# A change to a kernel

A Trainium2 kernel in Tile for eight cores. Each change is traced through the code before it is run; then its result is given, and at the end why.

## The inputs

From the reference program:

~~~python
kernel_name = 'mk_decoder_preln_d1_seqx_r4_b06325'
~~~

The reference program's inputs, by name, type and shape, before any split over the cores:

~~~text
x: bfloat16 [2, 512, 1024]
ctx_4096: bfloat16 [2, 1024, 1024]
L0_attn_Wq: bfloat16 [1024, 1024]
L0_attn_Wk: bfloat16 [1024, 1024]
L0_attn_Wv: bfloat16 [1024, 1024]
L0_attn_Wo: bfloat16 [1024, 1024]
L0_xattn_x1_scale: bfloat16 [1]
L0_xattn_x1_zp: bfloat16 [1]
L0_xattn_x2_scale: bfloat16 [1]
L0_xattn_x2_zp: bfloat16 [1]
L0_ffn_gate_w: bfloat16 [2752, 1024]
L0_ffn_up_w: bfloat16 [2752, 1024]
L0_ffn_down_w: bfloat16 [1024, 2752]
L0_ffn_gate_a: bfloat16 [16, 1024]
L0_ffn_gate_b: bfloat16 [2752, 16]
L0_ffn_up_a: bfloat16 [16, 1024]
L0_ffn_up_b: bfloat16 [2752, 16]
L0_ffn_down_a: bfloat16 [16, 2752]
L0_ffn_down_b: bfloat16 [1024, 16]
~~~

## The kernel

This version passes the check below.

~~~python
import math
import numpy as np
import concourse.bass as bass
import concourse.tile as tile
from concourse import mybir
F32 = mybir.dt.float32
BF = mybir.dt.bfloat16
U8 = mybir.dt.uint8
ALU = mybir.AluOpType
ACTF = mybir.ActivationFunctionType
AX = mybir.AxisListType
GROUPS = [list(range(8))]
EPS = 1e-5
SCALE = 1.0 / math.sqrt(32.0)
HT = [(128 * t, 128) for t in range(9)] + [(1152, 96), (1248, 128)]
def input_shard_spec():
    hg = ("core_b", "hbm")
    return {
        "x": ("core_a", None, None),
        "ctx_4096": ("core_a", None, None),
        "L0_attn_Wq": (hg, None),
        "L0_attn_Wk": (hg, None),
        "L0_attn_Wv": (hg, None),
        "L0_ffn_gate_w": ("hbm", None),
        "L0_ffn_up_w": ("hbm", None),
        "L0_ffn_down_w": (None, "hbm"),
        "L0_ffn_gate_b": ("hbm", None),
        "L0_ffn_up_b": ("hbm", None),
        "L0_ffn_down_a": (None, "hbm"),
    }
def _tables():
    inv = 1.0 / 10000.0 ** (np.arange(0, 32, 2, dtype=np.float64) / 32)
    fr = np.arange(512, dtype=np.float64)[:, None] * inv[None, :]
    emb = np.concatenate([fr, fr], axis=-1)
    cos = np.tile(np.cos(emb).T, (4, 1)).astype(np.float32)
    sin = np.tile(np.sin(emb).T, (4, 1)).astype(np.float32)
    rotT = np.zeros((128, 128), np.float32)
    for h in range(4):
        for j in range(16):
            rotT[32 * h + 16 + j, 32 * h + j] = -1.0
            rotT[32 * h + j, 32 * h + 16 + j] = 1.0
    return np.concatenate([cos, sin, rotT, np.eye(128, dtype=np.float32)], axis=1)
def kernel(tc, ins, outs):
    nc = tc.nc
    out = outs[0]
    x, ctx = ins["x"], ins["ctx_4096"]
    table = nc.inline_tensor(_tables(), name="tables")
    pid_sp = nc.sync.partition_id()
    pid_v = nc.vector.partition_id()
    with (
        tc.sbuf_pool(name="keep", bufs=1) as keep,
        tc.sbuf_pool(name="small", bufs=1) as small,
    ):
        woT = keep.tile([128, 8, 1024], BF, name="woT")
        cq = keep.tile([128, 8, 1024], BF, name="cq")
        gT = keep.tile([128, 8, 1376], BF, name="gT")
        uT = keep.tile([128, 8, 1376], BF, name="uT")
        dT = keep.tile([128, 11, 1024], BF, name="dT")
        aT = keep.tile([128, 8, 64], BF, name="aT")
        daT = keep.tile([128, 11, 16], BF, name="daT")
        bT = keep.tile([48, 1408], BF, name="bT")
        dbT = keep.tile([16, 1024], BF, name="dbT")
        tabs = keep.tile([128, 1280], F32, name="tabs")
        ident = keep.tile([128, 128], BF, name="ident")
        rotT = keep.tile([128, 128], BF, name="rotT")
        ones = keep.tile([128, 32], BF, name="ones")
        epst = keep.tile([128, 1], F32, name="epst")
        xown = keep.tile([128, 1024], BF, name="xown")
        qsc = keep.tile([128, 4], F32, name="qsc")
        qscb = keep.tile([128, 4], BF, name="qscb")
        att = tc.sbuf_pool(name="att", bufs=1)
        with (
            att as ap,
            tc.psum_pool(name="ps1", bufs=2) as ps,
            tc.psum_pool(name="psacc", bufs=1) as psacc,
        ):
            xr = ap.tile([128, 4, 1024], BF, name="xr")
            xn = ap.tile([128, 4, 1024], BF, name="xn")
            xnT = ap.tile([128, 8, 512], BF, name="xnT")
            wT = {n: ap.tile([128, 8, 256], BF, name="w" + n) for n in "qkv"}
            for t in range(4):
                nc.sync.dma_start(out=xr[:, t, :], in_=x[0, 128 * t : 128 * t + 128, :])
            nc.scalar.dma_start(out=tabs[:], in_=table[:, :])
            for n, lo in (("q", 0), ("k", 0), ("v", None), ("q", 128), ("k", 128)):
                w = ins["L0_attn_W" + n]
                if lo is None:
                    nc.sync.dma_start_transpose(out=wT[n][:], in_=w[:, :])
                else:
                    nc.sync.dma_start_transpose(
                        out=wT[n][:, :, lo : lo + 128], in_=w[lo : lo + 128, :]
                    )
            nc.sync.dma_start(out=xown[:], in_=x[0, bass.ds((pid_sp % 4) * 128, 128), :])
            for i, n in enumerate(("x1_scale", "x1_zp", "x2_scale", "x2_zp")):
                nc.scalar.dma_start(
                    out=qscb[:, i : i + 1],
                    in_=ins["L0_xattn_" + n][None, :].broadcast_to([128, 1]),
                )
            gbn = ap.tile([128, 11, 48], BF, name="gbn")
            dbn = ap.tile([128, 8, 16], BF, name="dbn")
            nc.gpsimd.memset(gbn[:], 0.0)
            nc.gpsimd.memset(aT[:], 0.0)
            for off, n in ((0, "gate"), (32, "up")):
                b = ins[f"L0_ffn_{n}_b"]
                nc.scalar.dma_start(
                    out=gbn[:, 0:9, off : off + 16],
                    in_=b[0:1152, :].rearrange("(t p) r -> p t r", p=128),
                )
                nc.scalar.dma_start(out=gbn[0:96, 9, off : off + 16], in_=b[1152:1248, :])
                nc.scalar.dma_start(out=gbn[:, 10, off : off + 16], in_=b[1248:1376, :])
            nc.scalar.dma_start(
                out=dbn[:], in_=ins["L0_ffn_down_b"].rearrange("(t p) r -> p t r", p=128)
            )
            nc.sync.dma_start_transpose(out=woT[:], in_=ins["L0_attn_Wo"][:, :])
            cr = ap.tile([128, 8, 1024], BF, name="cr")
            for t in range(4):
                nc.sync.dma_start(
                    out=cr[:, 2 * t : 2 * t + 2, :],
                    in_=ctx[0, 256 * t : 256 * t + 256, :].rearrange("(c p) f -> p c f", p=128),
                )
            nc.vector.memset(ones[:], 1.0)
            nc.vector.memset(epst[:], EPS)
            nc.vector.tensor_copy(rotT[:], tabs[:, 1024:1152])
            nc.vector.tensor_copy(ident[:], tabs[:, 1152:1280])
            cos, sin = tabs[:, 0:512], tabs[:, 512:1024]
            st = ap.tile([128, 4, 2, 6], F32, name="st")
            mv = ap.tile([128, 4, 2], F32, name="mv")
            rs = ap.tile([128, 4], F32, name="rs")
            for t in range(4):
                for c in range(2):
                    nc.vector.bn_stats(st[:, t, c, :], xr[:, t, 512 * c : 512 * c + 512])
                nc.vector.bn_aggr(mv[:, t, :], st[:, t, :, :])
                nc.scalar.activation(rs[:, t : t + 1], mv[:, t, 1:2], ACTF.Ln, bias=epst[:])
                nc.scalar.activation(rs[:, t : t + 1], rs[:, t : t + 1], ACTF.Exp, scale=-0.5)
                nc.vector.tensor_scalar(
                    xn[:, t, :], xr[:, t, :], mv[:, t, 0:1], rs[:, t : t + 1],
                    op0=ALU.subtract, op1=ALU.mult,
                )
                tp = ps.tile([128, 8, 128], BF, name="tp", tag="a")
                for k in range(8):
                    nc.tensor.transpose(tp[:, k, :], xn[:, t, 128 * k : 128 * k + 128], ident[:])
                if t % 2 == 0:
                    nc.scalar.copy(xnT[:, :, 128 * t : 128 * t + 128], tp[:])
                else:
                    nc.vector.tensor_copy(xnT[:, :, 128 * t : 128 * t + 128], tp[:])
            qk = {}
            v = ap.tile([128, 4, 256], BF, name="v")
            def proj(n, g):
                p = ps.tile([128, 512], F32, name="pqk", tag="a")
                for k in range(8):
                    nc.tensor.matmul(
                        p[:], lhsT=wT[n][:, k, 128 * g : 128 * g + 128], rhs=xnT[:, k, :],
                        start=(k == 0), stop=(k == 7),
                    )
                raw = ap.tile([128, 512], BF, name="raw", bufs=2)
                nc.scalar.copy(raw[:], p[:])
                r = ps.tile([128, 512], F32, name="prot", tag="a")
                nc.tensor.matmul(r[:], lhsT=rotT[:], rhs=raw[:], start=True, stop=True)
                t1 = ap.tile([128, 512], BF, name="t1", bufs=2)
                t2 = ap.tile([128, 512], BF, name="t2", bufs=2)
                nc.vector.tensor_tensor(t1[:], p[:], cos, op=ALU.mult)
                nc.vector.tensor_tensor(t2[:], r[:], sin, op=ALU.mult)
                o = ap.tile([128, 512], BF, name=f"o{n}{g}")
                nc.vector.tensor_tensor(o[:], t1[:], t2[:], op=ALU.add)
                qk[n, g] = o
            proj("q", 0)
            proj("k", 0)
            for t in range(4):
                p = ps.tile([128, 256], F32, name="pv", tag="a")
                for k in range(8):
                    nc.tensor.matmul(
                        p[:], lhsT=xnT[:, k, 128 * t : 128 * t + 128], rhs=wT["v"][:, k, :],
                        start=(k == 0), stop=(k == 7),
                    )
                nc.vector.tensor_copy(v[:, t, :], p[:])
            proj("q", 1)
            proj("k", 1)
            send = keep.tile([128, 8, 2, 128], BF, name="send")
            for g in range(2):
                av = psacc.tile([128, 512], F32, name="av")
                den = psacc.tile([128, 512], F32, name="den")
                for kc in range(4):
                    es = ap.tile([128, 4, 512], BF, name="es", bufs=2)
                    for half in range(2):
                        s = ps.tile([128, 2, 512], F32, name="s", tag="s")
                        for j in range(2):
                            h = 2 * half + j
                            nc.tensor.matmul(
                                s[:, j, :],
                                lhsT=qk["k", g][32 * h : 32 * h + 32, 128 * kc : 128 * kc + 128],
                                rhs=qk["q", g][32 * h : 32 * h + 32, :],
                                start=True, stop=True,
                            )
                        nc.scalar.activation(
                            es[:, 2 * half : 2 * half + 2, :], s[:], ACTF.Exp, scale=SCALE
                        )
                    for h in range(4):
                        nc.tensor.matmul(
                            av[32 * h : 32 * h + 32, :],
                            lhsT=v[:, kc, 128 * g + 32 * h : 128 * g + 32 * h + 32],
                            rhs=es[:, h, :], start=(kc == 0), stop=(kc == 3),
                        )
                    for h in range(4):
                        nc.tensor.matmul(
                            den[32 * h : 32 * h + 32, :], lhsT=ones[:, 0:32],
                            rhs=es[:, h, :], start=(kc == 0), stop=(kc == 3),
                        )
                rden = ap.tile([128, 512], F32, name="rden", bufs=2)
                nc.scalar.activation(rden[:], den[:], ACTF.Ln)
                nc.scalar.activation(rden[:], rden[:], ACTF.Exp, scale=-1.0)
                for b in range(2):
                    nc.vector.tensor_tensor(
                        send[:, 4 * b : 4 * b + 4, g, :],
                        av[:].rearrange("p (s t) -> p s t", s=4),
                        rden[:].rearrange("p (s t) -> p s t", s=4), op=ALU.mult,
                    )
            for t, (lo, n) in enumerate(HT):
                p = ps.tile([48, 128], BF, name="pb", tag="a")
                nc.tensor.transpose(p[:, 0:n], gbn[0:n, t, :], ident[0:n, 0:n])
                nc.vector.tensor_copy(bT[:, lo : lo + n], p[:, 0:n])
            p = ps.tile([16, 8, 128], BF, name="pdb", tag="a")
            for t in range(8):
                nc.tensor.transpose(p[:, t, :], dbn[:, t, :], ident[:])
            nc.vector.tensor_copy(dbT[:], p[:].rearrange("p t f -> p (t f)"))
            nc.vector.tensor_copy(qsc[:], qscb[:])
            inv = keep.tile([128, 2], F32, name="inv")
            nc.vector.reciprocal(inv[:, 0:1], qsc[:, 0:1])
            nc.vector.reciprocal(inv[:, 1:2], qsc[:, 2:3])
            nz = keep.tile([128, 2], F32, name="nz")
            nc.vector.tensor_scalar(nz[:, 0:1], qsc[:, 1:2], -1.0, None, op0=ALU.mult)
            nc.vector.tensor_scalar(nz[:, 1:2], qsc[:, 3:4], -1.0, None, op0=ALU.mult)
            ss = keep.tile([128, 1], F32, name="ss")
            nc.vector.tensor_tensor(ss[:], qsc[:, 0:1], qsc[:, 2:3], op=ALU.mult)
            for t in range(8):
                u = ap.tile([128, 1024], U8, name="cu", bufs=2)
                nc.gpsimd.tensor_scalar(u[:], cr[:, t, :], inv[:, 1:2], qsc[:, 3:4], op0=ALU.mult, op1=ALU.add)
                nc.gpsimd.tensor_scalar(cq[:, t, :], u[:], 1.0, nz[:, 1:2], op0=ALU.mult, op1=ALU.add)
        with (
            tc.sbuf_pool(name="mid", bufs=1) as mp,
            tc.psum_pool(name="ps2", bufs=2) as ps,
        ):
            recv = keep.tile([128, 8, 256], BF, name="recv")
            with tc.collective(replica_groups=GROUPS, shared_outs=[recv[:]], sems=1) as cc:
                (sem,) = cc.sems
                n = cc.remote_dma_broadcast_einops(
                    recv[:], send[:].rearrange("p s g t -> p s (g t)"), remote_sem=sem,
                    rearrange="R p S f -> S p R f",
                )
                cc.wait_inc(sem, n, acquire=[recv[:]])
            at = mp.tile([128, 1024], BF, name="at")
            nc.vector.tensor_copy(
                at[:], recv[:].rearrange("p r f -> p (r f)")[:, bass.ds((pid_v // 4) * 1024, 1024)]
            )
            gw, uw, dw = (ins[f"L0_ffn_{n}_w"] for n in ("gate", "up", "down"))
            nc.sync.dma_start_transpose(out=aT[:, :, 0:16], in_=ins["L0_ffn_gate_a"][:, :])
            nc.sync.dma_start_transpose(out=aT[:, :, 32:48], in_=ins["L0_ffn_up_a"][:, :])
            for lo, hi in ((0, 384), (384, 768), (768, 1152), (1152, 1376)):
                nc.sync.dma_start_transpose(out=gT[:, :, lo:hi], in_=gw[lo:hi, :])
                nc.sync.dma_start_transpose(out=uT[:, :, lo:hi], in_=uw[lo:hi, :])
            nc.sync.dma_start_transpose(out=daT[:, 0:10, :], in_=ins["L0_ffn_down_a"][:, 0:1280])
            nc.sync.dma_start_transpose(out=daT[:, 10:11, :], in_=ins["L0_ffn_down_a"][:, 1248:1376])
            nc.sync.dma_start_transpose(out=dT[:, 0:10, :], in_=dw[:, 0:1280])
            nc.sync.dma_start_transpose(out=dT[:, 10:11, :], in_=dw[:, 1248:1376])
            x1 = mp.tile([128, 1024], F32, name="x1")
            x2 = mp.tile([128, 1024], F32, name="x2")
            st2 = mp.tile([128, 2, 2, 6], F32, name="st2")
            mv2 = mp.tile([128, 2, 2], F32, name="mv2")
            rs2 = mp.tile([128, 2], F32, name="rs2")
            def norm(i, src):
                for c in range(2):
                    nc.vector.bn_stats(st2[:, i, c, :], src[:, 512 * c : 512 * c + 512])
                nc.vector.bn_aggr(mv2[:, i, :], st2[:, i, :, :])
                nc.scalar.activation(rs2[:, i : i + 1], mv2[:, i, 1:2], ACTF.Ln, bias=epst[:])
                nc.scalar.activation(rs2[:, i : i + 1], rs2[:, i : i + 1], ACTF.Exp, scale=-0.5)
            for c in range(2):
                p = ps.tile([128, 512], F32, name="pm", tag="a")
                for k in range(8):
                    nc.tensor.matmul(
                        p[:], lhsT=at[:, 128 * k : 128 * k + 128], rhs=woT[:, k, 512 * c : 512 * c + 512],
                        start=(k == 0), stop=(k == 7),
                    )
                nc.vector.tensor_tensor(
                    x1[:, 512 * c : 512 * c + 512], p[:], xown[:, 512 * c : 512 * c + 512], op=ALU.add
                )
            norm(0, x1)
            q1 = mp.tile([128, 1024], BF, name="q1")
            rsi = mp.tile([128, 1], F32, name="rsi")
            nc.vector.tensor_tensor(rsi[:], rs2[:, 0:1], inv[:, 0:1], op=ALU.mult)
            bi = mp.tile([128, 1], F32, name="bi")
            nc.vector.scalar_tensor_tensor(
                bi[:], mv2[:, 0, 0:1], rsi[:], qsc[:, 1:2], op0=ALU.mult, op1=ALU.subtract
            )
            nc.vector.tensor_scalar(bi[:], bi[:], -1.0, None, op0=ALU.mult)
            f = mp.tile([128, 1024], U8, name="f")
            nc.vector.tensor_scalar(f[:], x1[:], rsi[:], bi[:], op0=ALU.mult, op1=ALU.add)
            nc.vector.tensor_scalar(q1[:], f[:], 1.0, nz[:, 0:1], op0=ALU.mult, op1=ALU.add)
            def transposed(src, dst):
                p = ps.tile([128, 8, 128], BF, name="ptr", tag="a")
                for k in range(8):
                    nc.tensor.transpose(p[:, k, :], src[:, 128 * k : 128 * k + 128], ident[:])
                nc.vector.tensor_copy(dst, p[:])
            q1T = mp.tile([128, 8, 128], BF, name="q1T")
            transposed(q1, q1T[:])
            for c in range(2):
                p = ps.tile([128, 512], F32, name="pm", tag="a")
                for k in range(8):
                    nc.tensor.matmul(
                        p[:], lhsT=q1T[:, k, :], rhs=cq[:, k, 512 * c : 512 * c + 512],
                        start=(k == 0), stop=(k == 7),
                    )
                nc.vector.scalar_tensor_tensor(
                    x2[:, 512 * c : 512 * c + 512], p[:], ss[:], x1[:, 512 * c : 512 * c + 512],
                    op0=ALU.mult, op1=ALU.add,
                )
            norm(1, x2)
            h = mp.tile([128, 1024], BF, name="h")
            nc.vector.tensor_scalar(
                h[:], x2[:], mv2[:, 1, 0:1], rs2[:, 1:2], op0=ALU.subtract, op1=ALU.mult
            )
            hT = mp.tile([128, 8, 128], BF, name="hT")
            transposed(h, hT[:])
            hall = mp.tile([128, 8, 1024], BF, name="hall")
            with tc.collective(replica_groups=GROUPS, shared_outs=[hall[:]], sems=1) as cc:
                (sem,) = cc.sems
                n = cc.remote_dma_broadcast_einops(
                    hall[:], hT[:].rearrange("p k t -> p (k t)"), remote_sem=sem, repeat="R p f -> S p R f",
                )
                cc.wait_inc(sem, n, acquire=[hall[:]])
            mate = (pid_v // 2) * 2 + (1 - (pid_v % 2))
            hT2 = mp.tile([128, 8, 128], BF, name="hT2")
            nc.vector.tensor_copy(
                hT2[:].rearrange("p k t -> p (k t)"),
                hall[:].rearrange("p r f -> p (r f)")[:, bass.ds(mate * 1024, 1024)],
            )
            def gate_up(hx, name):
                hid = mp.tile([128, 11, 128], BF, name="hid" + name)
                tp = ps.tile([48, 128], F32, name="tlp", tag="a")
                for k in range(8):
                    nc.tensor.matmul(tp[:], lhsT=aT[:, k, 0:48], rhs=hx[:, k, :], start=(k == 0), stop=(k == 7))
                tl = mp.tile([48, 128], BF, name="tl" + name)
                nc.vector.tensor_copy(tl[:], tp[:])
                for t0 in range(0, 11, 4):
                    tiles = HT[t0 : t0 + 4]
                    gp = ps.tile([128, 4, 128], F32, name="gp", tag="g")
                    up = ps.tile([128, 4, 128], F32, name="up", tag="u")
                    for i, (lo, m) in enumerate(tiles):
                        for w, p, r0 in ((gT, gp, 0), (uT, up, 32)):
                            for k in range(8):
                                nc.tensor.matmul(
                                    p[0:m, i, :], lhsT=w[:, k, lo : lo + m], rhs=hx[:, k, :],
                                    start=(k == 0), stop=False,
                                )
                            nc.tensor.matmul(
                                p[0:m, i, :], lhsT=bT[r0 : r0 + 16, lo : lo + m], rhs=tl[r0 : r0 + 16, :],
                                start=False, stop=True,
                            )
                    sg = mp.tile([128, 4, 128], F32, name="sg", bufs=2)
                    full = [(0, len(tiles), 128)] if t0 < 8 else [(0, 1, 128), (1, 2, 96), (2, 3, 128)]
                    for a, b, m in full:
                        nc.scalar.activation(sg[0:m, a:b, :], gp[0:m, a:b, :], ACTF.Silu)
                        nc.vector.tensor_tensor(
                            hid[0:m, t0 + a : t0 + b, :], up[0:m, a:b, :], sg[0:m, a:b, :], op=ALU.mult
                        )
                return hid
            hid_o = gate_up(hT, "o")
            hid_m = gate_up(hT2, "m")
            def down(hid, name):
                tp = ps.tile([16, 128], F32, name="dlp", tag="a")
                for t, (lo, m) in enumerate(HT):
                    nc.tensor.matmul(tp[:], lhsT=daT[0:m, t, :], rhs=hid[0:m, t, :], start=(t == 0), stop=(t == 10))
                dl = mp.tile([16, 128], BF, name="dl" + name)
                nc.vector.tensor_copy(dl[:], tp[:])
                res = []
                for c in range(2):
                    p = ps.tile([128, 512], F32, name="pd", tag="u" if name == "m" else "g")
                    for t, (lo, m) in enumerate(HT):
                        nc.tensor.matmul(
                            p[:], lhsT=hid[0:m, t, :], rhs=dT[0:m, t, 512 * c : 512 * c + 512],
                            start=(t == 0), stop=False,
                        )
                    nc.tensor.matmul(
                        p[:], lhsT=dl[:], rhs=dbT[:, 512 * c : 512 * c + 512], start=False, stop=True
                    )
                    res.append(p)
                return res
            part = mp.tile([128, 1024], BF, name="part")
            for c, p in enumerate(down(hid_m, "m")):
                nc.scalar.copy(part[:, 512 * c : 512 * c + 512], p[:])
            pall = mp.tile([128, 8, 1024], BF, name="pall")
            y = mp.tile([128, 1024], BF, name="y")
            yall = mp.tile([128, 8, 1024], BF, name="yall")
            with tc.collective(replica_groups=GROUPS, shared_outs=[pall[:], yall[:]], sems=2) as cc:
                s1, s2 = cc.sems
                n = cc.remote_dma_broadcast_einops(
                    pall[:], part[:], remote_sem=s1, repeat="R p f -> S p R f",
                )
                cc.wait_inc(s1, n, acquire=[pall[:]])
                for c, p in enumerate(down(hid_o, "o")):
                    sl = slice(512 * c, 512 * c + 512)
                    nc.vector.tensor_tensor(x2[:, sl], p[:], x2[:, sl], op=ALU.add)
                    nc.vector.tensor_tensor(
                        y[:, sl], x2[:, sl],
                        pall[:].rearrange("p r f -> p (r f)")[:, bass.ds(mate * 1024 + 512 * c, 512)],
                        op=ALU.add,
                    )
                n = cc.remote_dma_broadcast_einops(
                    yall[:], y[:], remote_sem=s2, repeat="R p f -> S p R f",
                )
                cc.wait_inc(s2, n, acquire=[yall[:]])
            nc.sync.dma_start(
                out=out.rearrange("b (s p) f -> p (b s) f", p=128), in_=yall[:]
            )
~~~

## The check

Each version is built for the chip and then run in the instruction-level simulator with its race detector on. The run must end, and the outputs must be finite and agree with the reference within bounds. A version can fail by a data race, a semaphore race, a deadlock, NaN or inf, wrong values, a read of memory that it has not written, or a refusal by the build. The simulator fills memory that was never written with NaN and refuses most reads of bytes that still belong to an earlier tile. Tile gives a tile its slot at its first write; tiles of one tag take their slots in the order in which the code first writes them, while other ready work may be reordered; a deadlock over slots is found when the kernel is built. The race detector takes semaphore waits and drains, with what follows from them, as order. Queue order serves between TensorE's matmuls and transposes, except in the row-tile case below; on another engine it does not order a compute instruction's write after an earlier compute instruction's read, whatever the distance. It also counts as data races, when nothing orders them, two engines on one PSUM bank and 32-partition quadrant, reads included; two matmuls from different row tiles of one tiling mode into one bank and quadrant; and two Pool instructions in which different Q7 cores both read or both write the same 16 partitions, the cores being counted from each operand's start partition. A wait on an engine's compute instruction covers its earlier compute instructions. Most reads of SBUF or PSUM bytes last written under another tensor's name are refused, padding included.

## Change 1, to the kernel above

~~~diff
--- before.py
+++ after.py
@@ -39,12 +39,17 @@
         for j in range(16):
             rotT[32 * h + 16 + j, 32 * h + j] = -1.0
             rotT[32 * h + j, 32 * h + 16 + j] = 1.0
-    return np.concatenate([cos, sin, rotT, np.eye(128, dtype=np.float32)], axis=1)
+    return (
+        np.concatenate([cos, sin], axis=1),
+        np.concatenate([rotT, np.eye(128, dtype=np.float32)], axis=1).astype(mybir.dt.np(BF)),
+    )
 def kernel(tc, ins, outs):
     nc = tc.nc
     out = outs[0]
     x, ctx = ins["x"], ins["ctx_4096"]
-    table = nc.inline_tensor(_tables(), name="tables")
+    cs_np, ri_np = _tables()
+    cs_tab = nc.inline_tensor(cs_np, name="cs_tab")
+    ri_tab = nc.inline_tensor(ri_np, name="ri_tab")
     pid_sp = nc.sync.partition_id()
     pid_v = nc.vector.partition_id()
     with (
@@ -56,13 +61,13 @@
         gT = keep.tile([128, 8, 1376], BF, name="gT")
         uT = keep.tile([128, 8, 1376], BF, name="uT")
         dT = keep.tile([128, 11, 1024], BF, name="dT")
-        aT = keep.tile([128, 8, 64], BF, name="aT")
-        daT = keep.tile([128, 11, 16], BF, name="daT")
-        bT = keep.tile([48, 1408], BF, name="bT")
-        dbT = keep.tile([16, 1024], BF, name="dbT")
-        tabs = keep.tile([128, 1280], F32, name="tabs")
-        ident = keep.tile([128, 128], BF, name="ident")
-        rotT = keep.tile([128, 128], BF, name="rotT")
+        aT = keep.tile([128, 8, 128], BF, name="aT")
+        daT = keep.tile([128, 11, 128], BF, name="daT")
+        bT = keep.tile([128, 1376], BF, name="bT")
+        dbT = keep.tile([128, 1024], BF, name="dbT")
+        tabs = keep.tile([128, 1024], F32, name="tabs")
+        ri = keep.tile([128, 256], BF, name="ri")
+        rotT, ident = ri[:, 0:128], ri[:, 128:256]
         ones = keep.tile([128, 32], BF, name="ones")
         epst = keep.tile([128, 1], F32, name="epst")
         xown = keep.tile([128, 1024], BF, name="xown")
@@ -78,9 +83,11 @@
             xn = ap.tile([128, 4, 1024], BF, name="xn")
             xnT = ap.tile([128, 8, 512], BF, name="xnT")
             wT = {n: ap.tile([128, 8, 256], BF, name="w" + n) for n in "qkv"}
+            nc.scalar.preload_act_table_set("natural_log_exp_and_others")
             for t in range(4):
                 nc.sync.dma_start(out=xr[:, t, :], in_=x[0, 128 * t : 128 * t + 128, :])
-            nc.scalar.dma_start(out=tabs[:], in_=table[:, :])
+            nc.gpsimd.dma_start(out=ri[:], in_=ri_tab[:, :])
+            nc.gpsimd.dma_start(out=tabs[:], in_=cs_tab[:, :])
             for n, lo in (("q", 0), ("k", 0), ("v", None), ("q", 128), ("k", 128)):
                 w = ins["L0_attn_W" + n]
                 if lo is None:
@@ -89,82 +96,89 @@
                     nc.sync.dma_start_transpose(
                         out=wT[n][:, :, lo : lo + 128], in_=w[lo : lo + 128, :]
                     )
-            nc.sync.dma_start(out=xown[:], in_=x[0, bass.ds((pid_sp % 4) * 128, 128), :])
+            nc.vector.memset(ones[:], 1.0)
+            nc.vector.memset(epst[:], EPS)
+            gbn = ap.tile([128, 11, 128], BF, name="gbn")
+            dbn = ap.tile([128, 8, 128], BF, name="dbn")
+            nc.gpsimd.memset(gbn[:].bitcast(F32), 0.0)
+            nc.gpsimd.memset(dbn[:].bitcast(F32), 0.0)
+            nc.gpsimd.memset(aT[:].bitcast(F32), 0.0)
+            nc.gpsimd.memset(daT[:].bitcast(F32), 0.0)
             for i, n in enumerate(("x1_scale", "x1_zp", "x2_scale", "x2_zp")):
-                nc.scalar.dma_start(
+                nc.gpsimd.dma_start(
                     out=qscb[:, i : i + 1],
                     in_=ins["L0_xattn_" + n][None, :].broadcast_to([128, 1]),
                 )
-            gbn = ap.tile([128, 11, 48], BF, name="gbn")
-            dbn = ap.tile([128, 8, 16], BF, name="dbn")
-            nc.gpsimd.memset(gbn[:], 0.0)
-            nc.gpsimd.memset(aT[:], 0.0)
-            for off, n in ((0, "gate"), (32, "up")):
-                b = ins[f"L0_ffn_{n}_b"]
-                nc.scalar.dma_start(
-                    out=gbn[:, 0:9, off : off + 16],
-                    in_=b[0:1152, :].rearrange("(t p) r -> p t r", p=128),
-                )
-                nc.scalar.dma_start(out=gbn[0:96, 9, off : off + 16], in_=b[1152:1248, :])
-                nc.scalar.dma_start(out=gbn[:, 10, off : off + 16], in_=b[1248:1376, :])
-            nc.scalar.dma_start(
-                out=dbn[:], in_=ins["L0_ffn_down_b"].rearrange("(t p) r -> p t r", p=128)
-            )
-            nc.sync.dma_start_transpose(out=woT[:], in_=ins["L0_attn_Wo"][:, :])
             cr = ap.tile([128, 8, 1024], BF, name="cr")
             for t in range(4):
                 nc.sync.dma_start(
                     out=cr[:, 2 * t : 2 * t + 2, :],
                     in_=ctx[0, 256 * t : 256 * t + 256, :].rearrange("(c p) f -> p c f", p=128),
                 )
-            nc.vector.memset(ones[:], 1.0)
-            nc.vector.memset(epst[:], EPS)
-            nc.vector.tensor_copy(rotT[:], tabs[:, 1024:1152])
-            nc.vector.tensor_copy(ident[:], tabs[:, 1152:1280])
+            nc.sync.dma_start(out=xown[:], in_=x[0, bass.ds((pid_sp % 4) * 128, 128), :])
+            nc.sync.dma_start_transpose(out=woT[:], in_=ins["L0_attn_Wo"][:, :])
+            gw, uw, dw = (ins[f"L0_ffn_{n}_w"] for n in ("gate", "up", "down"))
+            WCH = ((0, 384), (384, 768), (768, 1152), (1152, 1376))
+            def load_gu(lo, hi):
+                nc.sync.dma_start_transpose(out=gT[:, :, lo:hi], in_=gw[lo:hi, :])
+                nc.sync.dma_start_transpose(out=uT[:, :, lo:hi], in_=uw[lo:hi, :])
+            load_gu(*WCH[0])
+            for off, n in ((0, "gate"), (32, "up")):
+                b = ins[f"L0_ffn_{n}_b"]
+                nc.gpsimd.dma_start(
+                    out=gbn[:, 0:9, off : off + 16],
+                    in_=b[0:1152, :].rearrange("(t p) r -> p t r", p=128),
+                )
+                nc.gpsimd.dma_start(out=gbn[0:96, 9, off : off + 16], in_=b[1152:1248, :])
+                nc.gpsimd.dma_start(out=gbn[:, 10, off : off + 16], in_=b[1248:1376, :])
+            nc.gpsimd.dma_start(
+                out=dbn[:, :, 0:16], in_=ins["L0_ffn_down_b"].rearrange("(t p) r -> p t r", p=128)
+            )
             cos, sin = tabs[:, 0:512], tabs[:, 512:1024]
             st = ap.tile([128, 4, 2, 6], F32, name="st")
             mv = ap.tile([128, 4, 2], F32, name="mv")
             rs = ap.tile([128, 4], F32, name="rs")
+            nm = ap.tile([128, 4], F32, name="nm")
             for t in range(4):
                 for c in range(2):
                     nc.vector.bn_stats(st[:, t, c, :], xr[:, t, 512 * c : 512 * c + 512])
                 nc.vector.bn_aggr(mv[:, t, :], st[:, t, :, :])
                 nc.scalar.activation(rs[:, t : t + 1], mv[:, t, 1:2], ACTF.Ln, bias=epst[:])
                 nc.scalar.activation(rs[:, t : t + 1], rs[:, t : t + 1], ACTF.Exp, scale=-0.5)
-                nc.vector.tensor_scalar(
-                    xn[:, t, :], xr[:, t, :], mv[:, t, 0:1], rs[:, t : t + 1],
-                    op0=ALU.subtract, op1=ALU.mult,
+                nc.vector.scalar_tensor_tensor(
+                    nm[:, t : t + 1], mv[:, t, 0:1], -1.0, rs[:, t : t + 1], op0=ALU.mult, op1=ALU.mult
+                )
+                nc.scalar.activation(
+                    xn[:, t, :], xr[:, t, :], ACTF.Identity, bias=nm[:, t : t + 1], scale=rs[:, t : t + 1]
                 )
                 tp = ps.tile([128, 8, 128], BF, name="tp", tag="a")
                 for k in range(8):
-                    nc.tensor.transpose(tp[:, k, :], xn[:, t, 128 * k : 128 * k + 128], ident[:])
-                if t % 2 == 0:
-                    nc.scalar.copy(xnT[:, :, 128 * t : 128 * t + 128], tp[:])
-                else:
-                    nc.vector.tensor_copy(xnT[:, :, 128 * t : 128 * t + 128], tp[:])
+                    nc.tensor.transpose(tp[:, k, :], xn[:, t, 128 * k : 128 * k + 128], ident)
+                nc.vector.tensor_copy(xnT[:, :, 128 * t : 128 * t + 128], tp[:])
             qk = {}
             v = ap.tile([128, 4, 256], BF, name="v")
             def proj(n, g):
                 p = ps.tile([128, 512], F32, name="pqk", tag="a")
-                for k in range(8):
-                    nc.tensor.matmul(
-                        p[:], lhsT=wT[n][:, k, 128 * g : 128 * g + 128], rhs=xnT[:, k, :],
-                        start=(k == 0), stop=(k == 7),
-                    )
-                raw = ap.tile([128, 512], BF, name="raw", bufs=2)
-                nc.scalar.copy(raw[:], p[:])
-                r = ps.tile([128, 512], F32, name="prot", tag="a")
-                nc.tensor.matmul(r[:], lhsT=rotT[:], rhs=raw[:], start=True, stop=True)
-                t1 = ap.tile([128, 512], BF, name="t1", bufs=2)
-                t2 = ap.tile([128, 512], BF, name="t2", bufs=2)
-                nc.vector.tensor_tensor(t1[:], p[:], cos, op=ALU.mult)
-                nc.vector.tensor_tensor(t2[:], r[:], sin, op=ALU.mult)
-                o = ap.tile([128, 512], BF, name=f"o{n}{g}")
-                nc.vector.tensor_tensor(o[:], t1[:], t2[:], op=ALU.add)
-                qk[n, g] = o
-            proj("q", 0)
-            proj("k", 0)
-            for t in range(4):
+                def mm(k0, k1):
+                    for k in range(k0, k1):
+                        nc.tensor.matmul(
+                            p[:], lhsT=wT[n][:, k, 128 * g : 128 * g + 128], rhs=xnT[:, k, :],
+                            start=(k == 0), stop=(k == 7),
+                        )
+                def fin():
+                    raw = ap.tile([128, 512], BF, name="raw", bufs=2)
+                    nc.scalar.copy(raw[:], p[:])
+                    r = ps.tile([128, 512], F32, name="prot", tag="a")
+                    nc.tensor.matmul(r[:], lhsT=rotT, rhs=raw[:], start=True, stop=True)
+                    t1 = ap.tile([128, 512], BF, name="t1", bufs=2)
+                    t2 = ap.tile([128, 512], BF, name="t2", bufs=2)
+                    nc.vector.tensor_tensor(t1[:], p[:], cos, op=ALU.mult)
+                    nc.vector.tensor_tensor(t2[:], r[:], sin, op=ALU.mult)
+                    o = ap.tile([128, 512], BF, name=f"o{n}{g}")
+                    nc.vector.tensor_tensor(o[:], t1[:], t2[:], op=ALU.add)
+                    qk[n, g] = o
+                return [lambda: mm(0, 4), lambda: (mm(4, 8), fin())]
+            def vproj(t):
                 p = ps.tile([128, 256], F32, name="pv", tag="a")
                 for k in range(8):
                     nc.tensor.matmul(
@@ -172,54 +186,85 @@
                         start=(k == 0), stop=(k == 7),
                     )
                 nc.vector.tensor_copy(v[:, t, :], p[:])
-            proj("q", 1)
-            proj("k", 1)
             send = keep.tile([128, 8, 2, 128], BF, name="send")
-            for g in range(2):
-                av = psacc.tile([128, 512], F32, name="av")
-                den = psacc.tile([128, 512], F32, name="den")
-                for kc in range(4):
-                    es = ap.tile([128, 4, 512], BF, name="es", bufs=2)
-                    for half in range(2):
-                        s = ps.tile([128, 2, 512], F32, name="s", tag="s")
-                        for j in range(2):
-                            h = 2 * half + j
-                            nc.tensor.matmul(
-                                s[:, j, :],
-                                lhsT=qk["k", g][32 * h : 32 * h + 32, 128 * kc : 128 * kc + 128],
-                                rhs=qk["q", g][32 * h : 32 * h + 32, :],
-                                start=True, stop=True,
-                            )
-                        nc.scalar.activation(
-                            es[:, 2 * half : 2 * half + 2, :], s[:], ACTF.Exp, scale=SCALE
+            es, acc = {}, {}
+            def score(g, kc, half):
+                if half == 0:
+                    es[g, kc] = ap.tile([128, 4, 512], BF, name="es", bufs=3)
+                s = ps.tile([128, 2, 512], F32, name="s", tag="s")
+                for j in range(2):
+                    h = 2 * half + j
+                    nc.tensor.matmul(
+                        s[:, j, :],
+                        lhsT=qk["k", g][32 * h : 32 * h + 32, 128 * kc : 128 * kc + 128],
+                        rhs=qk["q", g][32 * h : 32 * h + 32, :],
+                        start=True, stop=True,
+                    )
+                nc.scalar.activation(
+                    es[g, kc][:, 2 * half : 2 * half + 2, :], s[:], ACTF.Exp, scale=SCALE
+                )
+            def weigh(g, kc):
+                if kc == 0:
+                    acc[g] = (
+                        psacc.tile([128, 512], F32, name="av"),
+                        psacc.tile([128, 512], F32, name="den"),
+                    )
+                av, den = acc[g]
+                for h in range(4):
+                    nc.tensor.matmul(
+                        av[32 * h : 32 * h + 32, :],
+                        lhsT=v[:, kc, 128 * g + 32 * h : 128 * g + 32 * h + 32],
+                        rhs=es[g, kc][:, h, :], start=(kc == 0), stop=(kc == 3),
+                    )
+                for h in range(4):
+                    nc.tensor.matmul(
+                        den[32 * h : 32 * h + 32, :], lhsT=ones[:, 0:32],
+                        rhs=es[g, kc][:, h, :], start=(kc == 0), stop=(kc == 3),
+                    )
+                if kc == 3:
+                    rden = ap.tile([128, 512], F32, name="rden", bufs=2)
+                    nc.scalar.activation(rden[:], den[:], ACTF.Ln)
+                    nc.scalar.activation(rden[:], rden[:], ACTF.Exp, scale=-1.0)
+                    for b in range(2):
+                        nc.vector.tensor_tensor(
+                            send[:, 4 * b : 4 * b + 4, g, :],
+                            av[:].rearrange("p (s t) -> p s t", s=4),
+                            rden[:].rearrange("p (s t) -> p s t", s=4), op=ALU.mult,
                         )
-                    for h in range(4):
-                        nc.tensor.matmul(
-                            av[32 * h : 32 * h + 32, :],
-                            lhsT=v[:, kc, 128 * g + 32 * h : 128 * g + 32 * h + 32],
-                            rhs=es[:, h, :], start=(kc == 0), stop=(kc == 3),
-                        )
-                    for h in range(4):
-                        nc.tensor.matmul(
-                            den[32 * h : 32 * h + 32, :], lhsT=ones[:, 0:32],
-                            rhs=es[:, h, :], start=(kc == 0), stop=(kc == 3),
-                        )
-                rden = ap.tile([128, 512], F32, name="rden", bufs=2)
-                nc.scalar.activation(rden[:], den[:], ACTF.Ln)
-                nc.scalar.activation(rden[:], rden[:], ACTF.Exp, scale=-1.0)
-                for b in range(2):
-                    nc.vector.tensor_tensor(
-                        send[:, 4 * b : 4 * b + 4, g, :],
-                        av[:].rearrange("p (s t) -> p s t", s=4),
-                        rden[:].rearrange("p (s t) -> p s t", s=4), op=ALU.mult,
-                    )
-            for t, (lo, n) in enumerate(HT):
-                p = ps.tile([48, 128], BF, name="pb", tag="a")
-                nc.tensor.transpose(p[:, 0:n], gbn[0:n, t, :], ident[0:n, 0:n])
-                nc.vector.tensor_copy(bT[:, lo : lo + n], p[:, 0:n])
-            p = ps.tile([16, 8, 128], BF, name="pdb", tag="a")
+            for f in proj("q", 0) + proj("k", 0):
+                f()
+            steps = [(g, kc, half) for g in range(2) for kc in range(4) for half in range(2)]
+            fill = {1: [lambda t=t: vproj(t) for t in range(4)]}
+            pq = {}
+            def lazy(n, i):
+                if n not in pq:
+                    pq[n] = proj(n, 1)
+                pq[n][i]()
+            fill[3] = [lambda: lazy("q", 0)]
+            fill[4] = [lambda: lazy("q", 1)]
+            fill[5] = [lambda: lazy("k", 0)]
+            fill[6] = [lambda: lazy("k", 1)]
+            for i, st_ in enumerate(steps):
+                score(*st_)
+                for f in fill.get(i, ()):
+                    f()
+                if i >= 3 and i % 2 == 1:
+                    weigh(*steps[i - 2][:2])
+            weigh(1, 3)
+            for t0 in range(0, 11, 8):
+                p = ps.tile([128, 8, 128], BF, name="pb", tag="a")
+                for t in range(t0, min(11, t0 + 8)):
+                    lo, n = HT[t]
+                    nc.tensor.transpose(p[:, t - t0, 0:n], gbn[0:n, t, :], ident[0:n, 0:n])
+                if t0 == 0:
+                    nc.vector.tensor_copy(bT[:, 0:1024], p[:].rearrange("p t f -> p (t f)"))
+                else:
+                    nc.vector.tensor_copy(bT[:, 1024:1152], p[:, 0, :])
+                    nc.vector.tensor_copy(bT[:, 1152:1248], p[:, 1, 0:96])
+                    nc.vector.tensor_copy(bT[:, 1248:1376], p[:, 2, :])
+            p = ps.tile([128, 8, 128], BF, name="pdb", tag="a")
             for t in range(8):
-                nc.tensor.transpose(p[:, t, :], dbn[:, t, :], ident[:])
+                nc.tensor.transpose(p[:, t, :], dbn[:, t, :], ident)
             nc.vector.tensor_copy(dbT[:], p[:].rearrange("p t f -> p (t f)"))
             nc.vector.tensor_copy(qsc[:], qscb[:])
             inv = keep.tile([128, 2], F32, name="inv")
@@ -250,16 +295,10 @@
             nc.vector.tensor_copy(
                 at[:], recv[:].rearrange("p r f -> p (r f)")[:, bass.ds((pid_v // 4) * 1024, 1024)]
             )
-            gw, uw, dw = (ins[f"L0_ffn_{n}_w"] for n in ("gate", "up", "down"))
             nc.sync.dma_start_transpose(out=aT[:, :, 0:16], in_=ins["L0_ffn_gate_a"][:, :])
             nc.sync.dma_start_transpose(out=aT[:, :, 32:48], in_=ins["L0_ffn_up_a"][:, :])
-            for lo, hi in ((0, 384), (384, 768), (768, 1152), (1152, 1376)):
-                nc.sync.dma_start_transpose(out=gT[:, :, lo:hi], in_=gw[lo:hi, :])
-                nc.sync.dma_start_transpose(out=uT[:, :, lo:hi], in_=uw[lo:hi, :])
-            nc.sync.dma_start_transpose(out=daT[:, 0:10, :], in_=ins["L0_ffn_down_a"][:, 0:1280])
-            nc.sync.dma_start_transpose(out=daT[:, 10:11, :], in_=ins["L0_ffn_down_a"][:, 1248:1376])
-            nc.sync.dma_start_transpose(out=dT[:, 0:10, :], in_=dw[:, 0:1280])
-            nc.sync.dma_start_transpose(out=dT[:, 10:11, :], in_=dw[:, 1248:1376])
+            for ch in WCH[1:]:
+                load_gu(*ch)
             x1 = mp.tile([128, 1024], F32, name="x1")
             x2 = mp.tile([128, 1024], F32, name="x2")
             st2 = mp.tile([128, 2, 2, 6], F32, name="st2")
@@ -296,7 +335,7 @@
             def transposed(src, dst):
                 p = ps.tile([128, 8, 128], BF, name="ptr", tag="a")
                 for k in range(8):
-                    nc.tensor.transpose(p[:, k, :], src[:, 128 * k : 128 * k + 128], ident[:])
+                    nc.tensor.transpose(p[:, k, :], src[:, 128 * k : 128 * k + 128], ident)
                 nc.vector.tensor_copy(dst, p[:])
             q1T = mp.tile([128, 8, 128], BF, name="q1T")
             transposed(q1, q1T[:])
@@ -317,6 +356,7 @@
                 h[:], x2[:], mv2[:, 1, 0:1], rs2[:, 1:2], op0=ALU.subtract, op1=ALU.mult
             )
             hT = mp.tile([128, 8, 128], BF, name="hT")
+            nc.scalar.preload_act_table(ACTF.Silu)
             transposed(h, hT[:])
             hall = mp.tile([128, 8, 1024], BF, name="hall")
             with tc.collective(replica_groups=GROUPS, shared_outs=[hall[:]], sems=1) as cc:
@@ -331,26 +371,32 @@
                 hT2[:].rearrange("p k t -> p (k t)"),
                 hall[:].rearrange("p r f -> p (r f)")[:, bass.ds(mate * 1024, 1024)],
             )
+            nc.sync.dma_start_transpose(out=daT[:, 0:10, 0:16], in_=ins["L0_ffn_down_a"][:, 0:1280])
+            nc.sync.dma_start_transpose(out=daT[:, 10:11, 0:16], in_=ins["L0_ffn_down_a"][:, 1248:1376])
+            nc.sync.dma_start_transpose(out=dT[:, 0:10, :], in_=dw[:, 0:1280])
+            nc.sync.dma_start_transpose(out=dT[:, 10:11, :], in_=dw[:, 1248:1376])
             def gate_up(hx, name):
                 hid = mp.tile([128, 11, 128], BF, name="hid" + name)
-                tp = ps.tile([48, 128], F32, name="tlp", tag="a")
-                for k in range(8):
-                    nc.tensor.matmul(tp[:], lhsT=aT[:, k, 0:48], rhs=hx[:, k, :], start=(k == 0), stop=(k == 7))
-                tl = mp.tile([48, 128], BF, name="tl" + name)
-                nc.vector.tensor_copy(tl[:], tp[:])
+                tp = ps.tile([128, 128], F32, name="tlp", tag="a")
+                for k in range(8):
+                    nc.tensor.matmul(tp[:], lhsT=aT[:, k, :], rhs=hx[:, k, :], start=(k == 0), stop=(k == 7))
+                tl = mp.tile([128, 2, 128], BF, name="tl" + name)
+                nc.vector.memset(tl[:], 0.0)
+                nc.vector.tensor_copy(tl[0:16, 0, :], tp[0:16, :])
+                nc.vector.tensor_copy(tl[32:48, 1, :], tp[32:48, :])
                 for t0 in range(0, 11, 4):
                     tiles = HT[t0 : t0 + 4]
                     gp = ps.tile([128, 4, 128], F32, name="gp", tag="g")
                     up = ps.tile([128, 4, 128], F32, name="up", tag="u")
                     for i, (lo, m) in enumerate(tiles):
-                        for w, p, r0 in ((gT, gp, 0), (uT, up, 32)):
+                        for w, p, r0 in ((gT, gp, 0), (uT, up, 1)):
                             for k in range(8):
                                 nc.tensor.matmul(
                                     p[0:m, i, :], lhsT=w[:, k, lo : lo + m], rhs=hx[:, k, :],
                                     start=(k == 0), stop=False,
                                 )
                             nc.tensor.matmul(
-                                p[0:m, i, :], lhsT=bT[r0 : r0 + 16, lo : lo + m], rhs=tl[r0 : r0 + 16, :],
+                                p[0:m, i, :], lhsT=bT[:, lo : lo + m], rhs=tl[:, r0, :],
                                 start=False, stop=True,
                             )
                     sg = mp.tile([128, 4, 128], F32, name="sg", bufs=2)
@@ -363,49 +409,47 @@
                 return hid
             hid_o = gate_up(hT, "o")
             hid_m = gate_up(hT2, "m")
-            def down(hid, name):
-                tp = ps.tile([16, 128], F32, name="dlp", tag="a")
+            def down(hid, name, width, done):
+                tp = ps.tile([128, 128], F32, name="dlp", tag="a")
                 for t, (lo, m) in enumerate(HT):
                     nc.tensor.matmul(tp[:], lhsT=daT[0:m, t, :], rhs=hid[0:m, t, :], start=(t == 0), stop=(t == 10))
-                dl = mp.tile([16, 128], BF, name="dl" + name)
+                dl = mp.tile([128, 128], BF, name="dl" + name)
                 nc.vector.tensor_copy(dl[:], tp[:])
-                res = []
-                for c in range(2):
-                    p = ps.tile([128, 512], F32, name="pd", tag="u" if name == "m" else "g")
+                for c in range(1024 // width):
+                    sl = slice(width * c, width * c + width)
+                    p = ps.tile([128, width], F32, name="pd", tag="d")
                     for t, (lo, m) in enumerate(HT):
                         nc.tensor.matmul(
-                            p[:], lhsT=hid[0:m, t, :], rhs=dT[0:m, t, 512 * c : 512 * c + 512],
-                            start=(t == 0), stop=False,
+                            p[:], lhsT=hid[0:m, t, :], rhs=dT[0:m, t, sl], start=(t == 0), stop=False,
                         )
-                    nc.tensor.matmul(
-                        p[:], lhsT=dl[:], rhs=dbT[:, 512 * c : 512 * c + 512], start=False, stop=True
-                    )
-                    res.append(p)
-                return res
-            part = mp.tile([128, 1024], BF, name="part")
-            for c, p in enumerate(down(hid_m, "m")):
-                nc.scalar.copy(part[:, 512 * c : 512 * c + 512], p[:])
-            pall = mp.tile([128, 8, 1024], BF, name="pall")
-            y = mp.tile([128, 1024], BF, name="y")
-            yall = mp.tile([128, 8, 1024], BF, name="yall")
-            with tc.collective(replica_groups=GROUPS, shared_outs=[pall[:], yall[:]], sems=2) as cc:
-                s1, s2 = cc.sems
-                n = cc.remote_dma_broadcast_einops(
-                    pall[:], part[:], remote_sem=s1, repeat="R p f -> S p R f",
-                )
-                cc.wait_inc(s1, n, acquire=[pall[:]])
-                for c, p in enumerate(down(hid_o, "o")):
-                    sl = slice(512 * c, 512 * c + 512)
-                    nc.vector.tensor_tensor(x2[:, sl], p[:], x2[:, sl], op=ALU.add)
+                    nc.tensor.matmul(p[:], lhsT=dl[:], rhs=dbT[:, sl], start=False, stop=True)
+                    done(c, sl, p)
+            pall = [mp.tile([128, 8, 512], BF, name=f"pall{c}") for c in range(2)]
+            yall = [mp.tile([128, 8, 256], BF, name=f"yall{c}") for c in range(4)]
+            with tc.collective(
+                replica_groups=GROUPS, shared_outs=[t[:] for t in pall + yall], sems=6
+            ) as cc:
+                def mate_done(c, sl, p):
+                    part = mp.tile([128, 512], BF, name=f"part{c}")
+                    nc.scalar.copy(part[:], p[:])
+                    n = cc.remote_dma_broadcast_einops(
+                        pall[c][:], part[:], remote_sem=cc.sems[c], repeat="R p f -> S p R f",
+                    )
+                    cc.wait_inc(cc.sems[c], n, acquire=[pall[c][:]])
                     nc.vector.tensor_tensor(
-                        y[:, sl], x2[:, sl],
-                        pall[:].rearrange("p r f -> p (r f)")[:, bass.ds(mate * 1024 + 512 * c, 512)],
+                        x2[:, sl], x2[:, sl],
+                        pall[c][:].rearrange("p r f -> p (r f)")[:, bass.ds(mate * 512, 512)],
                         op=ALU.add,
                     )
-                n = cc.remote_dma_broadcast_einops(
-                    yall[:], y[:], remote_sem=s2, repeat="R p f -> S p R f",
-                )
-                cc.wait_inc(s2, n, acquire=[yall[:]])
-            nc.sync.dma_start(
-                out=out.rearrange("b (s p) f -> p (b s) f", p=128), in_=yall[:]
-            )
+                down(hid_m, "m", 512, mate_done)
+                def own_done(c, sl, p):
+                    y = mp.tile([128, 256], BF, name=f"y{c}")
+                    nc.vector.tensor_tensor(y[:], p[:], x2[:, sl], op=ALU.add)
+                    n = cc.remote_dma_broadcast_einops(
+                        yall[c][:], y[:], remote_sem=cc.sems[2 + c], repeat="R p f -> S p R f",
+                    )
+                    cc.wait_inc(cc.sems[2 + c], n, acquire=[yall[c][:]])
+                    nc.sync.dma_start(
+                        out=out.rearrange("b (s p) f -> p (b s) f", p=128)[:, :, sl], in_=yall[c][:]
+                    )
+                down(hid_o, "o", 256, own_done)
~~~

### Trace

1. Hunks in order.
 - `_tables` returns an F32 cos/sin array and a BF rot/identity array; there are two inline tensors.
 - `keep`: aT, daT, bT and dbT become 128 wide or 128 partitions; tabs shrinks to 1024 columns; ri replaces rotT and ident.
 - Activation table preload; small DMAs move to gpsimd; gbn and dbn become 128 wide with F32 bitcast memsets.
 - First gate/up chunk loads early.
 - Normalisation runs on ScalarE through `nm`.
 - proj is split into two parts; score and weigh are software-pipelined; es gets `bufs=3`.
 - Bias transposes are batched eight to a bank.
 - down_a and dT loads move after the second collective; Silu is preloaded.
 - tl becomes `[128, 2, 128]`; down takes a callback, pd takes tag "d"; pall splits in 2, yall in 4, with 6 semaphores.

2. Are the new tables legal? rotT is `ri[:, 0:128]` and ident is `ri[:, 128:256]`, matching the concatenation order. cos and sin stay at 0:512 and 512:1024 of tabs. Values 0, 1 and -1 are exact in BF. The printed lines do not show whether `dt.np`, `bitcast` or the preload calls exist; nothing rests on that here.

3. Normalisation: nm = mean × -1.0 × rs, then Identity gives rs·x + nm = (x − mean)·rs. Both [128,1] operands are F32, written before the activation reads them. This closes on the algebra.

4. Pipeline, by hand. Steps run i = 0..15. i=1 runs vproj for t = 0..3. i=3 writes the first half of q1 and then runs weigh(0,0), since `steps[1]` is (0,0). i=4 finishes q1, i=5 and 6 do k1, and i=8 scores g=1, after both entries of `qk` exist. i=9 weighs (0,3), i=11 weighs (1,0), i=15 weighs (1,2), and the trailing call weighs (1,3). Every chunk is weighed once.

5. Can slots of tag "a" block? Through i=4, q1's pqk holds one slot and prot takes the other; t1 and t2 free them before k1 is written. For `proj("q", 0) + proj("k", 0)` both tile() calls come first, but the first writes go q, prot, k, prot. At most two es tiles await weighing. av of g=1 waits for g=0's send at i=9, which precedes it. No cycle.

6. PSUM banks. Phase one: a 2, s 2×2, av 1, den 1: 8. Phase two: tags a, g, u and d at two banks each: 8. Row tiles: score places each 32-row head of a half in its own bank, and step i+2 reuses a slot with the same half, hence the same row tiles, with the Exp read between. PSUM fits exactly.

7. Padded operands. bT has gate rows 0..15, up rows 32..47 and zeros elsewhere, from the full gbn memset. tl is zeroed, then rows 0:16 of plane 0 and rows 32:48 of plane 1 are filled; each product therefore selects one bias. Columns 48..127 of aT are zero, so tp's other rows are finite. daT columns 16..127 and dbn columns 16..127 are zero, so dl's extra rows contribute nothing. Bias batch: eight tiles make 0:1024, then 1024:1152, 1152:1248 and 1248:1376, all of bT's 1376 columns. No unwritten byte is read: `p[:, 1, 0:96]` stops at the written width.

8. The tail. `mate * 512` indexes the 512-wide rank block. mate_done adds pall into x2 for both halves before own_done reads 256-column slices. Semaphores 0,1 serve pall and 2..5 serve yall, one wait each, so no increment is shared. Every core sends chunk c before waiting for it, so a blocking wait still has its senders. The output DMA covers four column slices.

9. Does SBUF still hold phase one? Growth is about 10 KB, so bytes per partition, at 32-byte padding.
 - keep: woT 16384, cq 16384, gT 22016, uT 22016, dT 22528: 99328. aT 2048, daT 2816, bT 2752, dbT 2048: 108992. tabs 4096, ri 512, ones 64: 113664. epst 32, xown 2048, qsc 32, qscb 32: 115808. send 4096, inv, nz and ss 96: 120000. recv 4096: 124096.
 - att: xr, xn, xnT 24576; weights 12288: 36864. gbn 2816, dbn 2048, cr 16384: 58112. st 192, mv, rs, nm 96: 58400. raw, t1, t2 6144: 64544. Four o tiles 4096, v 2048: 70688. es 3×4096 = 12288: 82976. rden 4096, cu 2048: 89120.
 - Sum 213216.

10. The limit: the Trainium skill's SBUF page gives 224 KiB active less 16 KiB descriptor scratch, about 208 KiB, or 212992 bytes. The sum exceeds that by 224 bytes. Dropping the padding saves under 200 bytes and leaves it still over. The old version: keep 121696 plus att 81440 = 203136, which fits.

11. Could recv be left out? It is first written after att closes. If a pool reserves its tags for its whole life, recv counts, since `keep` encloses `att`. If space is taken only at first write, the sum without recv is 209120 and fits. The printed lines do not settle that. Phase two is smaller: mid comes to about 86 KB beside 124096, within the limit.

12. Weighing: sequence, values and synchronisation close. The remaining danger is the phase-one space, 224 bytes over when `keep` and `att` are each reserved whole, which the build would meet before anything runs. The forecast is a build refusal for lack of space, with real doubt from the thin margin and recv's late first write. If it passes, the riskiest new access is the full-height bT × tl product, closed by `nc.vector.memset(tl[:], 0.0)` and the gbn memset.

Verdict before the run: the build refuses it (chance of passing: 42 in 100).

### Result

The version was refused by the build.

~~~text
ValueError: Not enough space for pool "att" with 87.03125 kb per partition, max_allocated=0 in MemoryType.SB. There was 86.65625 kb per partition left
Pool allocated at kernel.py:91
~~~

## Trying a fix

Steps 9 and 10 found it. The message's 87.03125 kb is their 89120 bytes for `att`; its 86.65625 kb left is 88736 bytes, 384 short. Dropping `bufs=2` from `rden`, whose two uses lie far apart, frees 2048 and keeps the change's pipeline and padding.

~~~diff
--- before.py
+++ after.py
@@ -223,5 +223,5 @@
                     )
                 if kc == 3:
-                    rden = ap.tile([128, 512], F32, name="rden", bufs=2)
+                    rden = ap.tile([128, 512], F32, name="rden")
                     nc.scalar.activation(rden[:], den[:], ACTF.Ln)
                     nc.scalar.activation(rden[:], rden[:], ACTF.Exp, scale=-1.0)
~~~

`att` falls to 87072 bytes against 88736 left, and `mid` needs 86240, so both pools fit. The second `rden` write waits for the two group-0 multiplications, which never depend on it, so no cycle arises. The remaining risk is a second fault that the refusal hid: the bitcast memsets, the strided transposes into `daT`, or the six-semaphore tail. All of them close on reading. Chance of passing: 81 in 100.

The patched version passed the check.

The pass confirms that 2048 bytes fewer in `att` let the build place it and that the remaining code holds in the simulator; the patched version was not run on a chip. The patch cures the fault and gives up no overlap: `av` has one slot, so group 1's first `av` matmuls wait for group 0's multiplications, and the last of group 1's four `es` tiles takes the slot that those matmuls free. Group 1's last `den` matmuls read that tile, so its `Ln` already followed group 0's multiplications. No hunk of the change is taken back. Lowering `es` to `bufs=2` would free 4096 bytes but undo one.

## Why change 1 failed

The rule that decides comes from the message: a pool's whole footprint must fit in what is left when it is reserved. Before the change the two pools came to 203136 bytes together, which left room. The change added 7680 bytes to the inner pool: 4096 for the third `es` slot, 1760 for `gbn`, 1792 for `dbn` and 32 for `nm`. It added 2400 to `keep`: `aT` 1024 and `daT` 2464 more, `bT` 64 and the tables 1024 less.

On a chip. The build refuses this version, so no program exists and nothing reaches a chip.

The trace in hindsight. Step 9 decided it, since its sum for the inner pool is exact. Step 10's subtraction from 212992 is right, but step 12 took it for the build's overrun and set that too low: "224 bytes over" should be 384. The other 160 bytes lie in the limit or in reservations that the printed lines do not itemise; the Trainium skill's SBUF page gives only about 208 KiB.

The result answers step 11's doubt: `recv` is counted although its first write comes after the inner pool closes. Without it, 212992 less 120000 would leave 92992 bytes, and even 160 less would have been enough. Step 11 left that open, so the forecast rested partly on a guess about reservation.

To carry over. When a change widens tiles, adds them or raises `bufs` in a nested pool or in one around it, add up the bytes of the inner pool and of every pool around it, counting tiles first written after the inner pool closes, and treat a total within a few hundred bytes of the limit as undecided.
